# Deeper prefetch of gathered token tiles in the expert phase, with semaphores in place of Pool drains

A Trainium2 kernel in raw Bass, reviewed for correctness before it was run.

## The reference

~~~python
import numpy as np
import jax
import jax.numpy as jnp
def _softmax(x, axis=-1):
    return jax.nn.softmax(x, axis=axis)
def _gelu(x):
    return jax.nn.gelu(x, approximate=True)
def _silu(x):
    return jax.nn.silu(x)
def _sigmoid(x):
    return jax.nn.sigmoid(x)
def _layernorm(x, axis=-1, eps=1e-05):
    m = jnp.mean(x, axis=axis, keepdims=True)
    v = jnp.var(x, axis=axis, keepdims=True)
    return (x - m) / jnp.sqrt(v + eps)
def _scatter_add(tgt, idx, src, axis=0):
    return tgt.at[idx].add(src)
def _segment_sum(src, seg, n):
    return jax.ops.segment_sum(src, seg, n)
kernel_name = 'mk_flamingo_gated_d1_seqx_r4_5b22e5'
def setup_inputs(seed: int=0):
    np.random.seed(seed)
    _w = jnp.asarray
    def _rec_inputs():
        import jax
        import jax.numpy as jnp
        _rk = jax.random.key(seed)
        x = -0.000125 + 0.9999 * jax.random.normal(jax.random.fold_in(_rk, 1), (4, 512, 512), jnp.float32)
        _lenS = 512 - jax.random.randint(jax.random.fold_in(_rk, 7), (4,), 0, max(1, 512 // 4) + 1, jnp.int32)
        _lenS2 = 512 - jax.random.randint(jax.random.fold_in(_rk, 8), (4,), 0, max(1, 512 // 4) + 1, jnp.int32)
        fside_BxS2xS2_0 = -3.05549e-07 + 0.0199987 * jax.random.normal(jax.random.fold_in(_rk, 11), (4, 512, 512), jnp.float32)
        _ctx_1024P = jax.random.normal(jax.random.fold_in(_rk, 12), (4, 16, 256), jnp.float32)
        _ctx_1024c = jax.random.dirichlet(jax.random.fold_in(_rk, 512), 0.3 * jnp.ones((16,), jnp.float32), (4, 512))
        _ctx_1024t = jnp.einsum('bsk,bkd->bsd', _ctx_1024c, _ctx_1024P)
        _ctx_1024t = _ctx_1024t * jax.lax.rsqrt(jnp.mean(jnp.square(_ctx_1024t)) + 1e-12) * 0.953939
        ctx_1024 = 6.82029e-06 + 0.0200006 * (_ctx_1024t + 0.3 * jax.random.normal(jax.random.fold_in(_rk, 612), (4, 512, 256), jnp.float32))
        _g = jax.random.normal(jax.random.fold_in(_rk, 9001), (2, 1), jnp.float32)
        _g = jnp.sign(_g) * jnp.maximum(jnp.abs(_g), 1.0) + (_g == 0) * 1.0
        g_xattn = _g[0]
        g_ffn = _g[1]
        return (x, fside_BxS2xS2_0, ctx_1024, g_xattn, g_ffn)
    x, fside_BxS2xS2_0, ctx_1024, g_xattn, g_ffn = _rec_inputs()
    def _L0_xattn_setup():
        import jax, jax.numpy as jnp
        import numpy as np
        EPS = 1e-06
        QMAX = 127.0
        def _smooth_quant_linear(x, w):
            amax_x = jnp.max(jnp.abs(x), axis=0)
            amax_w = jnp.max(jnp.abs(w), axis=0)
            s = jnp.sqrt(jnp.maximum(amax_x, EPS) / jnp.maximum(amax_w, EPS))
            s = jnp.maximum(s, EPS)
            xs = x / s
            ws = w * s
            x_scale = jnp.maximum(jnp.max(jnp.abs(xs), axis=-1, keepdims=True), EPS) / QMAX
            w_scale = jnp.maximum(jnp.max(jnp.abs(ws), axis=-1, keepdims=True), EPS) / QMAX
            x_q = jnp.clip(jnp.round(xs / x_scale), -QMAX, QMAX)
            w_q = jnp.clip(jnp.round(ws / w_scale), -QMAX, QMAX)
            return x_q @ w_q.T * x_scale * w_scale.T
        def _expert_forward(xe, guw, dw):
            h = _smooth_quant_linear(xe, guw)
            gate, up = jnp.split(h, 2, axis=-1)
            a = jax.nn.silu(gate) * up
            return _smooth_quant_linear(a, dw)
        key = jax.random.key(seed)
        k1, k2, k3 = jax.random.split(key, 3)
        E, T, D, I = (8, 512, 512, 256)
        x = jax.random.normal(k1, (E, T, D), dtype=jnp.float32)
        gate_up_weight = jax.random.normal(k2, (E, 2 * I, D), dtype=jnp.float32) * 0.02
        down_weight = jax.random.normal(k3, (E, D, I), dtype=jnp.float32) * 0.02
        return {'x': x, 'gate_up_weight': gate_up_weight, 'down_weight': down_weight}
    _L0_xattn_all = _L0_xattn_setup()
    _L0_xattn_in = {k: v for k, v in _L0_xattn_all.items() if k in ()}
    del _L0_xattn_all
    def _L0_ffn_setup():
        import jax, jax.numpy as jnp
        import numpy as np
        TOP_K = 2
        key = jax.random.key(seed)
        ks = jax.random.split(key, 5)
        B, T, C, E, F = (2, 512, 512, 8, 256)
        scale = 0.02
        return {'x': jax.random.normal(ks[0], (B, T, C), jnp.float32), 'w_router': jax.random.normal(ks[1], (C, E), jnp.float32) * scale, 'w1': jax.random.normal(ks[2], (E, C, F), jnp.float32) * scale, 'w3': jax.random.normal(ks[3], (E, C, F), jnp.float32) * scale, 'w2': jax.random.normal(ks[4], (E, F, C), jnp.float32) * scale}
    _L0_ffn_all = _L0_ffn_setup()
    _L0_ffn_in = {k: v for k, v in _L0_ffn_all.items() if k in ('w_router', 'w1', 'w3', 'w2')}
    del _L0_ffn_all
    return {'x': x, 'fside_BxS2xS2_0': fside_BxS2xS2_0, 'ctx_1024': ctx_1024, 'g_xattn': g_xattn, 'g_ffn': g_ffn, 'L0_ffn_w_router': _L0_ffn_in['w_router'], 'L0_ffn_w1': _L0_ffn_in['w1'], 'L0_ffn_w3': _L0_ffn_in['w3'], 'L0_ffn_w2': _L0_ffn_in['w2']}
def reference(x, fside_BxS2xS2_0, ctx_1024, g_xattn, g_ffn, L0_ffn_w_router, L0_ffn_w1, L0_ffn_w3, L0_ffn_w2):
    import jax
    import jax.numpy as jnp
    def _L0_xattn_ref(x, gate_up_weight, down_weight):
        import jax, jax.numpy as jnp
        import numpy as np
        EPS = 1e-06
        QMAX = 127.0
        def _smooth_quant_linear(x, w):
            amax_x = jnp.max(jnp.abs(x), axis=0)
            amax_w = jnp.max(jnp.abs(w), axis=0)
            s = jnp.sqrt(jnp.maximum(amax_x, EPS) / jnp.maximum(amax_w, EPS))
            s = jnp.maximum(s, EPS)
            xs = x / s
            ws = w * s
            x_scale = jnp.maximum(jnp.max(jnp.abs(xs), axis=-1, keepdims=True), EPS) / QMAX
            w_scale = jnp.maximum(jnp.max(jnp.abs(ws), axis=-1, keepdims=True), EPS) / QMAX
            x_q = jnp.clip(jnp.round(xs / x_scale), -QMAX, QMAX)
            w_q = jnp.clip(jnp.round(ws / w_scale), -QMAX, QMAX)
            return x_q @ w_q.T * x_scale * w_scale.T
        def _expert_forward(xe, guw, dw):
            h = _smooth_quant_linear(xe, guw)
            gate, up = jnp.split(h, 2, axis=-1)
            a = jax.nn.silu(gate) * up
            return _smooth_quant_linear(a, dw)
        return jax.vmap(_expert_forward)(x, gate_up_weight, down_weight)
    def _L0_ffn_ref(x, w_router, w1, w3, w2):
        import jax, jax.numpy as jnp
        import numpy as np
        TOP_K = 2
        B, T, C = x.shape
        xt = x.reshape(-1, C)
        N = xt.shape[0]
        E = w_router.shape[1]
        logits = xt @ w_router
        top_vals, top_idx = jax.lax.top_k(logits, TOP_K)
        probs = jax.nn.softmax(top_vals.astype(jnp.float32), axis=1).astype(xt.dtype)
        w = jnp.zeros((N, E), xt.dtype).at[jnp.arange(N)[:, None], top_idx].add(probs)
        g = jnp.einsum('nc,ecf->enf', xt, w1)
        u = jnp.einsum('nc,ecf->enf', xt, w3)
        h = jax.nn.silu(g) * u
        outs = jnp.einsum('enf,efc->enc', h, w2)
        y = jnp.einsum('enc,ne->nc', outs, w)
        return y.reshape(B, T, C)
    x = x + jnp.tanh(g_xattn[0]) * _L0_xattn_ref(_layernorm(x, axis=-1), fside_BxS2xS2_0, ctx_1024)
    x = x + jnp.tanh(g_ffn[0]) * _L0_ffn_ref(_layernorm(x, axis=-1), L0_ffn_w_router, L0_ffn_w1, L0_ffn_w3, L0_ffn_w2)
    return x
_drawn_inputs = setup_inputs
def setup_inputs(seed=0):
    import zlib
    import numpy as np
    out = dict(_drawn_inputs(seed))
    spreads = {}
    factors = {'L0_ffn_w_router': 2.792}
    for name, (base, spread) in spreads.items():
        noise = np.random.default_rng([zlib.crc32(name.encode()), seed]).standard_normal(out[name].shape)
        drawn = base * np.exp(spread * noise) if base else spread * noise
        out[name] = jnp.asarray(drawn.astype(out[name].dtype))
    for name, factor in factors.items():
        out[name] = (out[name] * factor).astype(out[name].dtype)
    return out
~~~

## The kernel before

This version passed the check below.

Parts that the change does not touch are left out, as marked.

~~~python
from contextlib import ExitStack
import numpy as np
import concourse.bass as bass
from concourse import mybir
P = 128
B, T, D, F1 = 4, 512, 512, 256
E, F = 8, 256
O1 = 2 * F1
NT = T // P
CD, CF = D // P, F1 // P
NTOK = B * T
CH = NTOK // P
TILES = (2 * NTOK + E * (P - 1)) // P
TCOLS = TILES + 1
ROW = D + 16
EPS = 1e-6
QMAX = 127.0
LN_EPS = 1e-5
MAGIC = 1.5 * 2.0 ** 23
XS, WS, HS = 2.0 ** 8, 2.0 ** 8, 2.0 ** 6
C_ID, C_TID, C_G1, C_P, C_MAG, C_NMAG, C_HALF, C_NHALF, C_EPS, C_END = 0, 128, 256, 256 + TCOLS, 298, 299, 300, 304, 308, 312
H_ID, H_TRI, H_ONE, H_PRE, H_SUM, H_IOTA, H_END = 0, 128, 256, 384, 512, 520, 648
def constant_tables():
    p = np.arange(P)
    ie = np.arange(CH * E)
    f = np.zeros((P, C_END), np.float32)
    f[:, C_ID:C_ID + P] = np.eye(P)
    f[:, C_TID:C_TID + P] = (ie // E)[None, :] * P + p[:, None]
    f[:, C_G1:C_G1 + TCOLS] = np.arange(TCOLS)[None, :] + 1
    f[:, C_P] = p
    f[:, C_MAG], f[:, C_NMAG] = MAGIC, -MAGIC
# ... lines 32 to 34 left out
    h[:, H_ID:H_ID + P] = np.eye(P)
    h[:, H_TRI:H_TRI + P] = p[:, None] < p[None, :]
    h[:, H_ONE:H_ONE + P] = 1.0
    same = (ie % E)[:, None] == (ie % E)[None, :]
    h[:, H_PRE:H_PRE + P] = same & ((ie // E)[:, None] < (ie // E)[None, :])
    h[:, H_SUM:H_SUM + E] = (ie % E)[:, None] == np.arange(E)[None, :]
    h[:, H_IOTA:H_IOTA + P] = p[None, :]
    return f, h
RING = 6
USES = ([("w", c) for c in range(CD)] + [("d", c) for c in range(CF)] + [("x", c) for c in range(CD)]
        + [("s", 0), ("r", 0)] + [("xq", c) for c in range(CD)] + [("wq", c) for c in range(CD)] + [("ws", 0)]
        + [("a", c) for c in range(CF)] + [("s2", 0), ("r2", 0)] + [("dq", c) for c in range(CF)] + [("ds", 0)]
        + [("aq", c) for c in range(CF)] + [("y", i) for i in range(NT)] + [("l", 0), ("l", 1)])
assert len(USES) % RING == 0
PLACE = {u: (n % RING, n // RING + 1) for n, u in enumerate(USES)}
ROUND = len(USES) // RING
def build(nc, x, guw, dww, gx, gf, wr, w1, w3, w2, cf, ch, out):
    f32, f16, bf16 = mybir.dt.float32, mybir.dt.float16, mybir.dt.bfloat16
    i32, u32 = mybir.dt.int32, mybir.dt.uint32
    ALU, ACT, AX = mybir.AluOpType, mybir.ActivationFunctionType, mybir.AxisListType
    ctx = ExitStack()
    with ctx:
        def sb(name, shape, dt=f32):
            return ctx.enter_context(nc.sbuf_tensor(name, shape, dt))
        def sem(name):
            return ctx.enter_context(nc.semaphore(name))
# ... lines 61 to 65 left out
        rows = nc.dram_tensor("rows", [NTOK, ROW], i32).ap()
# ... lines 67 to 82 left out
        def carve(shape, dt=f32):
# ... lines 84 to 86 left out
            at[0] += size
            assert at[0] <= arena_words, at[0]
            if dt is not f32:
                v = v.bitcast(dt)
            if len(shape) == 2:
                v = v.rearrange("p (a b) -> p a b", a=shape[0])
            if len(shape) == 3:
                v = v.rearrange("p (a b c) -> p a b c", a=shape[0], b=shape[1])
            return v
        x_in = [carve([NT, D]) for _ in range(2)]
        w_in = [carve([O1 // P, D]) for _ in range(2)]
# ... lines 98 to 102 left out
        wqT = carve([CD, O1], bf16)
        aqT = carve([CF, T], bf16)
        dqT = carve([CF, D], bf16)
        s_row = carve([D])
        s2_row = carve([F1])
        wsc_row = carve([O1])
        dsc_row = carve([D])
        parts_words = carve([NT, D], i32)
        parts = parts_words.rearrange("p i d -> p (i d)").bitcast(f16).rearrange("p (i h d) -> p i h d", i=NT, h=2)
        x2T = hb.rearrange("p i (c t) -> p i c t", c=CD)
        stage_w = [carve([1024]) for _ in range(3)]
        at[0] = 0
        onehot = carve([E, P], f16)
        tile_eq = carve([CH * E, TCOLS], f16)
        wtab = carve([CH, 16])
        xg = [carve([ROW], i32) for _ in range(2)]
        xT = [carve([2 * CD, P], f16) for _ in range(2)]
        sil = [carve([F]) for _ in range(2)]
        hf = [carve([F]) for _ in range(2)]
        hp = [carve([2, F], f16) for _ in range(2)]
        hT = [carve([2 * F // P, P], f16) for _ in range(2)]
        yo = [carve([D]) for _ in range(2)]
        slots = carve([TCOLS], u32)
        zero_u = carve([1], u32)
        idx_g, idx_s = carve([2], u32), carve([2], u32)
        wcols = carve([TCOLS])
        gate_cell = carve([1])
        texp = carve([TCOLS], i32)
        tcol = carve([TCOLS], i32)
        rt = [carve([CH, E]) for _ in range(14)]
        rs1 = [carve([CH]) for _ in range(8)]
        r8 = [carve([E]) for _ in range(6)]
        rT = [carve([TCOLS]) for _ in range(4)]
        rc = carve([TCOLS, E])
        tot_sb = carve([P], f16)
        mask16 = carve([CH * E], f16)
        ident = consts[:, C_ID:C_ID + P]
        ident16 = consth[:, H_ID:H_ID + P]
        mag, nmag = consts[:, C_MAG:C_MAG + 1], consts[:, C_NMAG:C_NMAG + 1]
        bns = small[:, 0:24].rearrange("p (i s) -> p i s", i=NT)
# ... lines 143 to 156 left out
        bank = [ctx.enter_context(nc.psum_tensor(f"bank{n}", [P, 512], f32)) for n in range(8)]
# ... lines 158 to 168 left out
        xs_done, xsc_done, xq_done = sem("xs_done"), sem("xsc_done"), sem("xq_done")
        wsc_done, wq_done = sem("wsc_done"), sem("wq_done")
        h_done, silu_done, a_done = sem("h_done"), sem("silu_done"), sem("a_done")
        ratio2_done, sqrt2_done, s2_done, s2row_done = sem("ratio2_done"), sem("sqrt2_done"), sem("s2_done"), sem("s2row_done")
        as_done, asc_done, aq_done = sem("as_done"), sem("asc_done"), sem("aq_done")
        ds_done, dsc_done, dq_done = sem("ds_done"), sem("dsc_done"), sem("dq_done")
        x1_done, x1_st = sem("x1_done"), [sem("x1_st0"), sem("x1_st1")]
        bn2_done, mv2_done, rstd2_done, x2_done = sem("bn2_done"), sem("mv2_done"), sem("rstd2_done"), sem("x2_done")
        hi_done, lo_done, parts_st, x2T_done = sem("hi_done"), sem("lo_done"), sem("parts_st"), sem("x2T_done")
        tanh_done, wscaled, w_hi, w_lo = sem("tanh_done"), sem("wscaled"), sem("w_hi"), sem("w_lo")
        r_step, r_exp, r_tot, r_totsb, r_pre = sem("r_step"), sem("r_exp"), sem("r_tot"), sem("r_totsb"), sem("r_pre")
        oh_ready, oh_used, eq_ready, slots_ps, slots_ready = (sem("oh_ready"), sem("oh_used"), sem("eq_ready"),
                                                              sem("slots_ps"), sem("slots_ready"))
        drm_done, r_mask, r_diff, r_wtab, r_tables = sem("drm_done"), sem("r_mask"), sem("r_diff"), sem("r_wtab"), sem("r_tables")
        yo_free = sem("yo_free")
        wtab_st, gate_open = sem("wtab_st"), sem("gate_open")
        gathered, xT_ps, xT_sb, wcol_done = sem("gathered"), sem("xT_ps"), sem("xT_sb"), sem("wcol_done")
        gu_ready, sil_ready, hf_ready = sem("gu_ready"), sem("sil_ready"), sem("hf_ready")
        hhi_ready, hlo_ready, hT_ps, hT_sb = sem("hhi_ready"), sem("hlo_ready"), sem("hT_ps"), sem("hT_sb")
        y_ps, y_sb, scattered = sem("y_ps"), sem("y_sb"), sem("scattered")
        def full(eng, b, use):
            r, n = PLACE[use]
            eng.wait_ge(ring_full[r], b * ROUND + n)
            return bank[r]
        def vacant(eng, b, use):
            r, n = PLACE[use]
            eng.wait_ge(ring_free[r], b * ROUND + n)
            return bank[r]
        def taken(eng, b, use):
            r, n = PLACE[use]
            eng.wait_ge(ring_free[r], b * ROUND + n + 1)
        def made(ins, use):
            ins.then_inc(ring_full[PLACE[use][0]], 1)
        def read(ins, use):
            ins.then_inc(ring_free[PLACE[use][0]], 1)
        def batches(eng, body):
            with eng.Fori(0, B // 2) as turn:
                for par in range(2):
                    body(turn * 2 + par, par)
        def tiles(eng, body):
            body(0, 0)
            with eng.Fori(0, (TILES - 3) // 2) as turn:
                body(turn * 2 + 1, 1)
                body(turn * 2 + 2, 0)
            body(TILES - 2, 1)
            body(TILES - 1, 0, last=True)
        def nth(v, g):
            return v[:, g:g + 1] if isinstance(g, int) else v[:, bass.ds(g, 1)]
        def route(dve):
            n = [0]
            def step(ins):
                n[0] += 1
                ins.then_inc(r_step, 1)
                dve.wait_ge(r_step, n[0])
            def over_experts(v):
                return v.unsqueeze(2).to_broadcast([P, CH, E])
            first = consts[:, C_TID:C_TID + 1]
            lg = logits[:, :, :]
            (pref, eq, first1, l2, eq2, first2, mask, w, pad, rank, q, pb, g1, tmp) = rt
            m1, k1, m2, k2, d, p2, p1, den = rs1
            taken(dve, B - 1, ("l", 0))
# ... lines 230 to 250 left out
            dve.wait_ge(r_tot, 1)
            nc.vector.tensor_copy(tot_sb, bank[0][:, 0:P]).then_inc(r_totsb, 1)
            dve.wait_ge(r_exp, 1)
            step(nc.vector.tensor_scalar(den, p2, 1.0, None, ALU.add))
# ... lines 255 to 286 left out
            per = CH * E // 4
            tiles1 = consts[:, C_G1:C_G1 + TCOLS]
            for k in range(4):
                nc.vector.tensor_tensor(tile_eq[:, k * per:(k + 1) * per, :],
                                        tiles1.unsqueeze(1).to_broadcast([P, per, TCOLS]),
                                        g1f[:, k * per:(k + 1) * per].unsqueeze(2).to_broadcast([P, per, TCOLS]),
                                        ALU.is_equal).then_inc(eq_ready, 1)
            pbf = pb.rearrange("p a b -> p (a b)")
            iota = consth[:, H_IOTA:H_IOTA + P]
            tokens = consts[:, C_TID:C_TID + P]
            with dve.Fori(0, CH) as i:
                for e in range(E):
                    dve.wait_ge(oh_used, i * E + e + 1)
                    nc.vector.tensor_scalar(onehot[:, e, :], iota, pbf[:, bass.ds(i * E + e, 1)],
                                            tokens[:, bass.ds(i * E + e, 1)],
                                            ALU.is_equal, ALU.mult).then_inc(oh_ready, 1)
            over, cnt, cl, padg = rT
            tiles1_e = tiles1.unsqueeze(2).to_broadcast([P, TCOLS, E])
            step(nc.vector.tensor_tensor(rc, tiles1_e, incl.unsqueeze(1).to_broadcast([P, TCOLS, E]), ALU.is_gt))
            step(nc.vector.tensor_reduce(cnt, rc, AX.X, ALU.add))
            step(nc.vector.tensor_scalar(cl, cnt, float(E - 1), None, ALU.min))
            step(nc.vector.tensor_copy(texp, cl))
            step(nc.vector.tensor_scalar(cnt, cnt, float(D), None, ALU.add))
            nc.vector.tensor_copy(tcol, cnt).then_inc(r_tables, 1)
            dve.wait_ge(r_tables, 1)
            step(nc.vector.tensor_scalar(over, tiles1, incl[:, E - 1:E], consts[:, C_P:C_P + 1], ALU.is_gt, ALU.mult))
            dve.wait_ge(slots_ps, 1)
            nc.vector.tensor_tensor(slots, over, bank[3][:, 0:TCOLS], ALU.add).then_inc(slots_ready, 1)
        def experts_vector(dve):
            def x_to_sbuf(g, s):
                col = dve.value_load(nth(tcol[0:1, :], g), min_val=D, max_val=D + E)
                dve.wait_ge(xT_ps, g + 1)
                nc.vector.tensor_copy(xT[s].rearrange("p a b -> p (a b)").bitcast(i32),
                                      bank[s][:, :].bitcast(i32)).then_inc(xT_sb, 1)
                nc.vector.tensor_copy(nth(wcols, g), xg[s].bitcast(f32)[:, bass.ds(col, 1)]).then_inc(wcol_done, 1)
            def h_tile(g, s):
                dve.wait_ge(sil_ready, g + 1)
                nc.vector.scalar_tensor_tensor(hf[s], bank[2 + s][:, F:2 * F], HS / (XS * WS), sil[s],
                                               ALU.mult, ALU.mult).then_inc(hf_ready, 1)
                dve.wait_ge(hhi_ready, g + 1)
                nc.vector.tensor_tensor(hp[s][:, 1, :], hf[s], hp[s][:, 0, :], ALU.subtract).then_inc(hlo_ready, 1)
            def hT_tile(g, s):
                dve.wait_ge(hT_ps, g + 1)
                nc.vector.tensor_copy(hT[s].rearrange("p a b -> p (a b)").bitcast(i32),
                                      bank[4 + s][:, 0:F].bitcast(i32)).then_inc(hT_sb, 1)
            def tile(g, s, last=False):
                hT_tile(g, s)
                if not last:
                    x_to_sbuf(g + 2, s)
                    h_tile(g + 1, 1 - s)
            x_to_sbuf(0, 0)
            x_to_sbuf(1, 1)
            h_tile(0, 0)
            tiles(dve, tile)
        block = ctx.enter_context(nc.Block())
        @block.sync
        def _(sp):
            sp.dma_start(consts[:, :], cf).then_inc(const_in, 16)
            def load_batch(b):
                if b >= 2:
                    sp.wait_ge(x1_st[b % 2], 16 * NT * (b // 2))
                sp.dma_start(x_in[b % 2], x_v[b]).then_inc(x_ld[b % 2], 16)
                if b >= 2:
                    full(sp, b - 2, ("wq", CD - 1))
                sp.dma_start(w_in[b % 2], w_v[b]).then_inc(w_ld[b % 2], 16)
# ... lines 352 to 372 left out
            sp.dma_start(rows.rearrange("(c p) n -> p c n", p=P)[:, :, D:ROW],
                         wtab.rearrange("p c n -> p (c n)").bitcast(i32).rearrange("p (c n) -> p c n", c=CH)).then_inc(wtab_st, 16)
        @block.vector
        def _(dve):
# ... lines 377 to 393 left out
            def batch(b, par):
# ... lines 395 to 410 left out
                for c in range(CD):
                    taken(dve, b, ("w", c))
                nc.vector.tensor_scalar(winv, wmax, EPS, None, ALU.max).then_inc(inv_done, 1)
                for c in range(CF):
                    taken(dve, b, ("d", c))
                nc.vector.tensor_scalar(dinv, dmax, EPS, None, ALU.max).then_inc(inv_done, 1)
                dve.wait_ge(inv_done, b * 4 + 2)
                nc.vector.reciprocal(winv, winv).then_inc(inv_done, 1)
# ... lines 419 to 425 left out
                dve.wait_ge(sqrt_done, b + 1)
                nc.vector.tensor_scalar(sv, sv, EPS, None, ALU.max).then_inc(s_done, 1)
                dve.wait_ge(s_done, b * 2 + 1)
                nc.vector.reciprocal(rv, sv).then_inc(s_done, 1)
                ps = full(dve, b, ("r", 0))
                for i in range(NT):
                    ins = nc.vector.tensor_tensor(xn[:, i, :], xn[:, i, :], ps[:, :], ALU.mult)
                    if i < NT - 1:
                        ins.then_inc(xs_done, 1)
                    else:
                        read(ins, ("r", 0))
                dve.wait_ge(xs_done, b * NT + NT - 1)
                taken(dve, b, ("r", 0))
                nc.vector.tensor_reduce(xrm, xn[:, :, :], AX.X, ALU.max, apply_absolute_value=True).then_inc(xs_done, 1)
                row_scale(b, xrm, xsc, xiv, xs_done, b * NT + NT, xsc_done)
                dve.wait_ge(xsc_done, b * 2 + 2)
# ... lines 442 to 444 left out
                for j in range(O1 // P):
                    dve.wait_ge(ws_done, b * NT + j + 1)
                    nc.vector.tensor_reduce(wrm[:, j:j + 1], wi[:, j, :], AX.X, ALU.max,
                                            apply_absolute_value=True).then_inc(wrm_done, 1)
                row_scale(b, wrm, wsc, wiv, wrm_done, b * 4 + 4, wsc_done)
                taken(dve, b, ("ws", 0))
# ... lines 451 to 463 left out
                dve.wait_ge(sqrt2_done, b + 1)
                nc.vector.tensor_scalar(s2v, s2v, EPS, None, ALU.max).then_inc(s2_done, 1)
                dve.wait_ge(s2_done, b * 2 + 1)
                nc.vector.reciprocal(r2v, s2v).then_inc(s2_done, 1)
                ps = full(dve, b, ("r2", 0))
                for i in range(NT):
                    ins = nc.vector.tensor_tensor(ab[:, i, :], ab[:, i, :], ps[:, 0:F1], ALU.mult)
                    if i < NT - 1:
                        ins.then_inc(as_done, 1)
                    else:
                        read(ins, ("r2", 0))
                dve.wait_ge(as_done, b * NT + NT - 1)
                taken(dve, b, ("r2", 0))
                nc.vector.tensor_reduce(arm, ab[:, :, :], AX.X, ALU.max, apply_absolute_value=True).then_inc(as_done, 1)
                row_scale(b, arm, asc, aiv, as_done, b * NT + NT, asc_done)
                dve.wait_ge(asc_done, b * 2 + 2)
# ... lines 480 to 482 left out
                dve.wait_ge(ds_done, b * NT + NT)
                nc.vector.tensor_reduce(drm, d_in, AX.X, ALU.max, apply_absolute_value=True).then_inc(drm_done, 1)
                row_scale(b, drm, dsc, div, drm_done, b + 1, dsc_done)
                taken(dve, b, ("ds", 0))
# ... lines 487 to 514 left out
        def _(act):
# ... lines 516 to 536 left out
            def batch(b, par):
# ... lines 538 to 557 left out
                for c in range(CF):
                    quantized(b, ("dq", c), dqT[:, c, :])
                from_ring(b, ("ds", 0), dsc_row)
                for c in range(CF):
                    quantized(b, ("aq", c), aqT[:, c, :])
                for i in range(NT):
                    act.wait_ge(x1_done, b * NT + i + 1)
                    act.dma_start(out_v[bass.ds(b, 1), :, i, :].rearrange("a p d -> (a p) d"),
                                  x_in[par][:, i, :]).then_inc(x1_st[par], 16)
                act.wait_ge(parts_st, b * 16 + 1)
# ... lines 568 to 570 left out
                for i in range(NT):
                    ps = full(act, b, ("y", i))
                    read(nc.scalar.activation(x2T[:, i, :, :].rearrange("p c t -> p (c t)"), ps[:, :],
                                              ACT.Copy), ("y", i))
                for h in range(2):
                    ps = full(act, b, ("l", h))
                    read(nc.scalar.activation(logits[:, bass.ds(b * NT + 2 * h, 2), :],
                                              ps[:, 0:2 * E].rearrange("p (i e) -> p i e", i=2), ACT.Copy), ("l", h))
                act.wait_ge(lo_done, b * NT + NT)
                act.dma_start(rows_v[bass.ds(b, 1), :, :, 0:D].rearrange("a p i n -> (a p) i n"),
                              parts_words).then_inc(parts_st, 16)
                expert_parts(b, 1)
            batches(act, batch)
            act.wait_ge(r_diff, 1)
            nc.scalar.activation(rs1[5], rs1[4], ACT.Exp).then_inc(r_exp, 1)
            def silu_high(g, s):
                act.wait_ge(gu_ready, g + 1)
                nc.scalar.activation(sil[s], bank[2 + s][:, 0:F], ACT.Silu, scale=1.0 / (XS * WS)).then_inc(sil_ready, 1)
                act.wait_ge(hf_ready, g + 1)
                nc.scalar.activation(hp[s][:, 0, :], hf[s], ACT.Copy).then_inc(hhi_ready, 1)
            def tile(g, s, last=False):
                if not last:
                    silu_high(g + 1, 1 - s)
                act.wait_ge(y_ps, g + 1)
                if not isinstance(g, int) or g >= 1:
                    act.wait_ge(yo_free, g)
                act.wait_ge(wcol_done, g + 1)
                nc.scalar.activation(yo[s], bank[6 + s][:, :], ACT.Copy, scale=nth(wcols, g)).then_inc(y_sb, 1)
            silu_high(0, 0)
            tiles(act, tile)
        @block.gpsimd
        def _(pool):
            half, nhalf = consts[:, C_HALF:C_HALF + 4], consts[:, C_NHALF:C_NHALF + 4]
            pool.wait_ge(const_in, 16 * 5)
            def inverse_root(b, var, var_done, out_, done):
                pool.wait_ge(var_done, b * NT + NT)
                nc.gpsimd.tensor_tensor(out_, var, consts[:, C_EPS:C_EPS + NT], ALU.add).then_inc(done, 1)
                pool.wait_ge(done, b * 2 + 1)
                nc.gpsimd.tensor_tensor(out_, out_, nhalf, ALU.pow).then_inc(done, 1)
            def low_parts(e):
                for k in range(3):
                    pool.wait_ge(w_hi, e * 3 + k + 1)
                    pool.wait_ge(wscaled, e * 3 + k + 1)
                    c = CD if k < 2 else F // P
                    if k < 2:
                        both = w13[:, bass.ds(e, 1), :, :, k * F:(k + 1) * F].rearrange("p e c h f -> p (e c) h f")
                    else:
                        both = wdn[:, bass.ds(e, 1), :, :, :].rearrange("p e c h f -> p (e c) h f")
                    nc.gpsimd.tensor_tensor(both[:, :, 1, :], stage_w[k].rearrange("p (c f) -> p c f", c=c),
                                            both[:, :, 0, :], ALU.subtract).then_inc(w_lo, 1)
            def batch(b, par):
                inverse_root(b, mv[:, :, 1], mv_done, rstd, rstd_done)
                pool.wait_ge(ratio_done, b + 1)
                nc.gpsimd.tensor_tensor(sv, ratio, half, ALU.pow).then_inc(sqrt_done, 1)
                taken(pool, b, ("s", 0))
                for j in range(O1 // P):
                    nc.gpsimd.tensor_tensor(w_in[par][:, j, :], w_in[par][:, j, :], s_row, ALU.mult).then_inc(ws_done, 1)
                low_parts(b * 2)
                pool.wait_ge(ratio2_done, b + 1)
                nc.gpsimd.tensor_tensor(s2v, ratio2, half[:, 0:CF], ALU.pow).then_inc(sqrt2_done, 1)
                taken(pool, b, ("s2", 0))
                for j in range(D // P):
                    nc.gpsimd.tensor_tensor(d_in[:, j, :], d_in[:, j, :], s2_row, ALU.mult).then_inc(ds_done, 1)
                inverse_root(b, mv2[:, :, 1], mv2_done, rstd2, rstd2_done)
                low_parts(b * 2 + 1)
            batches(pool, batch)
            pool.wait_ge(slots_ready, 1)
            nc.gpsimd.memset(zero_u, 0).then_inc(gate_open, 1)
            pool.wait_ge(wtab_st, 16)
            pool.wait_ge(parts_st, 1 + 16 * B)
            for par in range(2):
                pool.wait_ge(x1_st[par], 16 * NT * (B // 2))
            pool.wait_ge(gate_open, 1)
            def passed():
                return nc.gpsimd.tensor_tensor(gate_cell, consts[:, C_P:C_P + 1], consts[:, C_P:C_P + 1], ALU.mult)
            def gather(g, s):
                nc.gpsimd.tensor_copy(idx_g[:, s:s + 1], nth(slots, g))
                pool.drain()
                pool.indirect_dma_start(xg[s], None, rows, bass.IndirectOffsetOnAxis(idx_g[:, s:s + 1], 0)
                                        ).then_inc(gathered, 16)
            def tile(g, s, last=False):
                if not last:
                    pool.wait_ge(xT_ps, g + 1)
                    pool.wait_ge(wcol_done, g + 1)
                    passed()
                    gather(g + 2, s)
                pool.wait_ge(y_sb, g + 1 + 2)
                if isinstance(g, int) and g == 0:
                    passed()
                else:
                    pool.wait_ge(scattered, g * 16)
                    passed().then_inc(yo_free, 1)
                nc.gpsimd.tensor_copy(idx_s[:, s:s + 1], nth(slots, g))
                pool.drain()
                pool.indirect_dma_start(out_rows, bass.IndirectOffsetOnAxis(idx_s[:, s:s + 1], 0), yo[s], None,
                                        compute_op=ALU.add).then_inc(scattered, 16)
            gather(0, 0)
            gather(1, 1)
            tiles(pool, tile)
            pool.wait_ge(scattered, 16 * TILES)
        @block.tensor
        def _(pe):
            pe.wait_ge(const_in, 16 * 5)
            def spread(b, use, vec, n, at_=0):
                ps = vacant(pe, b, use)
                for c in range(n):
                    ins = nc.tensor.transpose(ps[:, c * P:(c + 1) * P], vec[:, c:c + 1].to_broadcast([P, P]), ident)
                made(ins, use)
            def turned(b, use, src, c, waits=None):
                ps = vacant(pe, b, use)
                for i in range(NT):
                    if waits:
                        waits(i)
                    ins = nc.tensor.transpose(ps[:, i * P:(i + 1) * P], src[:, i, c * P:(c + 1) * P], ident)
                made(ins, use)
            def batch(b, par):
                xi, wi = x_in[par], w_in[par]
# ... lines 688 to 693 left out
                for c in range(CD):
                    turned(b, ("x", c), xn, c, (lambda i: pe.wait_ge(xn_done, b * NT + i + 1)) if c == 0 else None)
                pe.wait_ge(s_done, b * 2 + 1)
                spread(b, ("s", 0), sv, CD)
                pe.wait_ge(s_done, b * 2 + 2)
                spread(b, ("r", 0), rv, CD)
                for c in range(CD):
                    turned(b, ("xq", c), xn, c, (lambda i: pe.wait_ge(xq_done, b * NT + i + 1)) if c == 0 else None)
                for c in range(CD):
                    turned(b, ("wq", c), wi, c, (lambda i: pe.wait_ge(wq_done, b * NT + i + 1)) if c == 0 else None)
                spread(b, ("ws", 0), wsc, O1 // P)
                for c in range(CD):
                    taken(pe, b, ("xq", c))
                    taken(pe, b, ("wq", c))
                for i in range(NT):
                    pe.wait_ge(prod_free[i % 2], b * 4 + i // 2 + 1)
                    for c in range(CD):
                        ins = nc.tensor.matmul(bank[6 + i % 2][:, :], xqT[:, c, i * P:(i + 1) * P], wqT[:, c, :],
                                               start=c == 0, stop=c == CD - 1)
                    ins.then_inc(prod_full[i % 2], 1)
                for c in range(CF):
                    turned(b, ("a", c), ab, c, (lambda i: pe.wait_ge(a_done, b * NT + i + 1)) if c == 0 else None)
                pe.wait_ge(s2_done, b * 2 + 2)
                spread(b, ("s2", 0), s2v, CF)
                spread(b, ("r2", 0), r2v, CF)
                for c in range(CF):
                    turned(b, ("dq", c), d_in, c, (lambda i: pe.wait_ge(dq_done, b * NT + i + 1)) if c == 0 else None)
                spread(b, ("ds", 0), dsc, D // P)
                for c in range(CF):
                    turned(b, ("aq", c), ab, c, (lambda i: pe.wait_ge(aq_done, b * NT + i + 1)) if c == 0 else None)
                for c in range(CF):
                    taken(pe, b, ("dq", c))
                    taken(pe, b, ("aq", c))
                for i in range(NT):
                    pe.wait_ge(prod_free[i % 2], b * 4 + 2 + i // 2 + 1)
                    for c in range(CF):
                        ins = nc.tensor.matmul(bank[6 + i % 2][:, :], aqT[:, c, i * P:(i + 1) * P], dqT[:, c, :],
                                               start=c == 0, stop=c == CF - 1)
                    ins.then_inc(prod_full[i % 2], 1)
                for i in range(NT):
                    pe.wait_ge(x2_done, b * NT + i + 1)
                    ps = vacant(pe, b, ("y", i))
                    for c in range(CD):
                        ins = nc.tensor.transpose(ps[:, c * P:(c + 1) * P], xn[:, i, c * P:(c + 1) * P], ident)
                    made(ins, ("y", i))
                for h in range(2):
                    ps = vacant(pe, b, ("l", h))
                    for i in (2 * h, 2 * h + 1):
                        taken(pe, b, ("y", i))
                        for c in range(CD):
                            ins = nc.tensor.matmul(ps[:, (i % 2) * E:(i % 2 + 1) * E], x2T[:, i, c, :], router[:, c, :],
                                                   start=c == 0, stop=c == CD - 1)
                    made(ins, ("l", h))
            batches(pe, batch)
            mask_h = mask16
            pe.wait_ge(r_mask, 1)
            nc.tensor.matmul(bank[0][:, 0:P], mask_h, consth[:, H_ONE:H_ONE + P], start=True, stop=True).then_inc(r_tot, 1)
            pe.wait_ge(r_totsb, 1)
            nc.tensor.matmul(bank[1][:, 0:P], consth[:, H_TRI:H_TRI + P], mask_h, start=True, stop=False)
            nc.tensor.matmul(bank[1][:, 0:P], tot_sb, consth[:, H_PRE:H_PRE + P], start=False, stop=True)
            nc.tensor.matmul(bank[2][:, 0:E], tot_sb, consth[:, H_SUM:H_SUM + E], start=True, stop=True).then_inc(r_pre, 1)
            pe.wait_ge(eq_ready, 4)
            def place_tokens(i, first=False, last=False):
                for e in range(E):
                    k = i * E + e
                    pe.wait_ge(oh_ready, k + 1)
                    rhs = tile_eq[:, k, :] if isinstance(k, int) else tile_eq[:, bass.ds(k, 1), :].rearrange("p k t -> p (k t)")
                    end = last and e == E - 1
                    nc.tensor.matmul(bank[3][:, 0:TCOLS], onehot[:, e, :], rhs, start=first and e == 0,
                                     stop=end).then_inc(slots_ps if end else oh_used, 1)
            place_tokens(0, first=True)
            with pe.Fori(1, CH - 1) as i:
                place_tokens(i)
            place_tokens(CH - 1, last=True)
            pe.wait_ge(r_tables, 1)
            def turn_x(g, s):
                ps = bank[s][:, :].bitcast(f16)
                pe.wait_ge(gathered, g * 16 + 16)
                for j in range(2 * CD):
                    ins = nc.tensor.transpose(ps[:, j * P:(j + 1) * P], xg[s][:, 0:D].bitcast(f16)[:, j * P:(j + 1) * P], ident16)
                ins.then_inc(xT_ps, 1)
            def three(ps, lhs, rhs, chunks):
                for c in range(chunks):
                    nc.tensor.matmul(ps, lhs(0, c), rhs(c, 0), start=c == 0, stop=False)
                    nc.tensor.matmul(ps, lhs(0, c), rhs(c, 1), start=False, stop=False)
                for c in range(chunks):
                    ins = nc.tensor.matmul(ps, lhs(1, c), rhs(c, 0), start=False, stop=c == chunks - 1)
                return ins
            def expert_of(g):
                return pe.value_load(nth(texp[0:1, :], g), min_val=0, max_val=E - 1)
            def gate_up(g, s):
                e = expert_of(g)
                pe.wait_ge(xT_sb, g + 1)
                three(bank[2 + s][:, :], lambda h, c: xT[s][:, h * CD + c, :],
                      lambda c, h: w13[:, bass.ds(e, 1), c, h, :].rearrange("p e f -> p (e f)"), CD).then_inc(gu_ready, 1)
            def turn_h(g, s):
                ps = bank[4 + s][:, 0:F].bitcast(f16)
                pe.wait_ge(hhi_ready, g + 1)
                pe.wait_ge(hlo_ready, g + 1)
                for h in range(2):
                    for c in range(F // P):
                        j = h * (F // P) + c
                        ins = nc.tensor.transpose(ps[:, j * P:(j + 1) * P], hp[s][:, h, c * P:(c + 1) * P], ident16)
                ins.then_inc(hT_ps, 1)
            def down(g, s):
                e = expert_of(g)
                pe.wait_ge(hT_sb, g + 1)
                pe.wait_ge(y_sb, g + 1)
                three(bank[6 + s][:, :], lambda h, c: hT[s][:, h * (F // P) + c, :],
                      lambda c, h: wdn[:, bass.ds(e, 1), c, h, :].rearrange("p e f -> p (e f)"), F // P).then_inc(y_ps, 1)
            def tile(g, s, last=False):
                if not last:
                    gate_up(g + 1, 1 - s)
                turn_h(g, s)
                if not last:
                    turn_x(g + 2, s)
                down(g, s)
            turn_x(0, 0)
            turn_x(1, 1)
            gate_up(0, 0)
            tiles(pe, tile)
_INS = ["x", "fside_BxS2xS2_0", "ctx_1024", "g_xattn", "g_ffn", "L0_ffn_w_router", "L0_ffn_w1", "L0_ffn_w3", "L0_ffn_w2"]
def kernel(**inputs):
    import concourse.bacc as bacc
    from concourse.bass_utils import run_bass_kernel_spmd
    nc = bacc.Bacc("TRN2", target_bir_lowering=False, num_devices=1)
    arrays, args = {}, []
    tables = dict(zip(("table_f32", "table_f16"), constant_tables()))
    for name in _INS + list(tables):
        a = np.ascontiguousarray(tables[name] if name in tables else inputs[name])
        arrays[f"in_{name}"] = a
        args.append(nc.dram_tensor(f"in_{name}", a.shape, mybir.dt.from_np(a.dtype), kind="ExternalInput").ap())
    args.append(nc.dram_tensor("out_0", (B, T, D), mybir.dt.float32, kind="ExternalOutput").ap())
    build(nc, *args)
    r = run_bass_kernel_spmd(nc, [arrays], core_ids=[0])
    return r.results[0]["out_0"]
~~~

## The change

The expert phase gathers token rows by indirect DMA on the Pool queue. The change raises the prefetch depth from two tiles to four: it gives `xg` and `idx_g` one slot per in-flight gather, unrolls the tile loop by `AHEAD`, and adds a table column for the extra gather past the end. It also replaces the `pool.drain()` before each indirect DMA with a completion semaphore on the index copy, and prepares the scatter index before the result tile is waited for. `exists` replaces the `last` flag, so the tail skips work for tiles that do not exist.

~~~diff
--- before.py
+++ after.py
@@ -10,9 +10,11 @@
 CD, CF = D // P, F1 // P
 NTOK = B * T
 CH = NTOK // P
 TILES = (2 * NTOK + E * (P - 1)) // P
-TCOLS = TILES + 1
+AHEAD = 4
+TCOLS = TILES + 2
+assert (TILES - 3) % AHEAD == 0
 ROW = D + 16
 EPS = 1e-6
 QMAX = 127.0
 LN_EPS = 1e-5
@@ -114,18 +116,18 @@
         at[0] = 0
         onehot = carve([E, P], f16)
         tile_eq = carve([CH * E, TCOLS], f16)
         wtab = carve([CH, 16])
-        xg = [carve([ROW], i32) for _ in range(2)]
+        xg = [carve([ROW], i32) for _ in range(AHEAD)]
         xT = [carve([2 * CD, P], f16) for _ in range(2)]
         sil = [carve([F]) for _ in range(2)]
         hf = [carve([F]) for _ in range(2)]
         hp = [carve([2, F], f16) for _ in range(2)]
         hT = [carve([2 * F // P, P], f16) for _ in range(2)]
         yo = [carve([D]) for _ in range(2)]
         slots = carve([TCOLS], u32)
         zero_u = carve([1], u32)
-        idx_g, idx_s = carve([2], u32), carve([2], u32)
+        idx_g, idx_s = carve([AHEAD], u32), carve([2], u32)
         wcols = carve([TCOLS])
         gate_cell = carve([1])
         texp = carve([TCOLS], i32)
         tcol = carve([TCOLS], i32)
@@ -180,9 +182,9 @@
         oh_ready, oh_used, eq_ready, slots_ps, slots_ready = (sem("oh_ready"), sem("oh_used"), sem("eq_ready"),
                                                               sem("slots_ps"), sem("slots_ready"))
         drm_done, r_mask, r_diff, r_wtab, r_tables = sem("drm_done"), sem("r_mask"), sem("r_diff"), sem("r_wtab"), sem("r_tables")
         yo_free = sem("yo_free")
-        wtab_st, gate_open = sem("wtab_st"), sem("gate_open")
+        wtab_st, gate_open, idx_g_done, idx_s_done = sem("wtab_st"), sem("gate_open"), sem("idx_g_done"), sem("idx_s_done")
         gathered, xT_ps, xT_sb, wcol_done = sem("gathered"), sem("xT_ps"), sem("xT_sb"), sem("wcol_done")
         gu_ready, sil_ready, hf_ready = sem("gu_ready"), sem("sil_ready"), sem("hf_ready")
         hhi_ready, hlo_ready, hT_ps, hT_sb = sem("hhi_ready"), sem("hlo_ready"), sem("hT_ps"), sem("hT_sb")
         y_ps, y_sb, scattered = sem("y_ps"), sem("y_sb"), sem("scattered")
@@ -206,13 +208,15 @@
                 for par in range(2):
                     body(turn * 2 + par, par)
         def tiles(eng, body):
             body(0, 0)
-            with eng.Fori(0, (TILES - 3) // 2) as turn:
-                body(turn * 2 + 1, 1)
-                body(turn * 2 + 2, 0)
-            body(TILES - 2, 1)
-            body(TILES - 1, 0, last=True)
+            with eng.Fori(0, (TILES - 3) // AHEAD) as turn:
+                for k in range(1, AHEAD + 1):
+                    body(turn * AHEAD + k, k % AHEAD)
+            body(TILES - 2, (TILES - 2) % AHEAD)
+            body(TILES - 1, (TILES - 1) % AHEAD)
+        def exists(g):
+            return not isinstance(g, int) or g < TILES
         def nth(v, g):
             return v[:, g:g + 1] if isinstance(g, int) else v[:, bass.ds(g, 1)]
         def route(dve):
             n = [0]
@@ -312,14 +316,15 @@
             step(nc.vector.tensor_scalar(over, tiles1, incl[:, E - 1:E], consts[:, C_P:C_P + 1], ALU.is_gt, ALU.mult))
             dve.wait_ge(slots_ps, 1)
             nc.vector.tensor_tensor(slots, over, bank[3][:, 0:TCOLS], ALU.add).then_inc(slots_ready, 1)
         def experts_vector(dve):
-            def x_to_sbuf(g, s):
+            def x_to_sbuf(g, q):
+                s = q % 2
                 col = dve.value_load(nth(tcol[0:1, :], g), min_val=D, max_val=D + E)
                 dve.wait_ge(xT_ps, g + 1)
                 nc.vector.tensor_copy(xT[s].rearrange("p a b -> p (a b)").bitcast(i32),
                                       bank[s][:, :].bitcast(i32)).then_inc(xT_sb, 1)
-                nc.vector.tensor_copy(nth(wcols, g), xg[s].bitcast(f32)[:, bass.ds(col, 1)]).then_inc(wcol_done, 1)
+                nc.vector.tensor_copy(nth(wcols, g), xg[q].bitcast(f32)[:, bass.ds(col, 1)]).then_inc(wcol_done, 1)
             def h_tile(g, s):
                 dve.wait_ge(sil_ready, g + 1)
                 nc.vector.scalar_tensor_tensor(hf[s], bank[2 + s][:, F:2 * F], HS / (XS * WS), sil[s],
                                                ALU.mult, ALU.mult).then_inc(hf_ready, 1)
@@ -328,13 +333,14 @@
             def hT_tile(g, s):
                 dve.wait_ge(hT_ps, g + 1)
                 nc.vector.tensor_copy(hT[s].rearrange("p a b -> p (a b)").bitcast(i32),
                                       bank[4 + s][:, 0:F].bitcast(i32)).then_inc(hT_sb, 1)
-            def tile(g, s, last=False):
-                hT_tile(g, s)
-                if not last:
-                    x_to_sbuf(g + 2, s)
-                    h_tile(g + 1, 1 - s)
+            def tile(g, q):
+                hT_tile(g, q % 2)
+                if exists(g + 2):
+                    x_to_sbuf(g + 2, (q + 2) % AHEAD)
+                if exists(g + 1):
+                    h_tile(g + 1, (q + 1) % 2)
             x_to_sbuf(0, 0)
             x_to_sbuf(1, 1)
             h_tile(0, 0)
             tiles(dve, tile)
@@ -587,10 +593,11 @@
                 act.wait_ge(gu_ready, g + 1)
                 nc.scalar.activation(sil[s], bank[2 + s][:, 0:F], ACT.Silu, scale=1.0 / (XS * WS)).then_inc(sil_ready, 1)
                 act.wait_ge(hf_ready, g + 1)
                 nc.scalar.activation(hp[s][:, 0, :], hf[s], ACT.Copy).then_inc(hhi_ready, 1)
-            def tile(g, s, last=False):
-                if not last:
+            def tile(g, q):
+                s = q % 2
+                if exists(g + 1):
                     silu_high(g + 1, 1 - s)
                 act.wait_ge(y_ps, g + 1)
                 if not isinstance(g, int) or g >= 1:
                     act.wait_ge(yo_free, g)
@@ -642,32 +649,34 @@
                 pool.wait_ge(x1_st[par], 16 * NT * (B // 2))
             pool.wait_ge(gate_open, 1)
             def passed():
                 return nc.gpsimd.tensor_tensor(gate_cell, consts[:, C_P:C_P + 1], consts[:, C_P:C_P + 1], ALU.mult)
-            def gather(g, s):
-                nc.gpsimd.tensor_copy(idx_g[:, s:s + 1], nth(slots, g))
-                pool.drain()
-                pool.indirect_dma_start(xg[s], None, rows, bass.IndirectOffsetOnAxis(idx_g[:, s:s + 1], 0)
+            def gather(g, q):
+                nc.gpsimd.tensor_copy(idx_g[:, q:q + 1], nth(slots, g)).then_inc(idx_g_done, 1)
+                pool.wait_ge(idx_g_done, g + 1)
+                passed()
+                pool.indirect_dma_start(xg[q], None, rows, bass.IndirectOffsetOnAxis(idx_g[:, q:q + 1], 0)
                                         ).then_inc(gathered, 16)
-            def tile(g, s, last=False):
-                if not last:
+            def tile(g, q):
+                s = q % 2
+                if exists(g + AHEAD):
                     pool.wait_ge(xT_ps, g + 1)
                     pool.wait_ge(wcol_done, g + 1)
-                    passed()
-                    gather(g + 2, s)
+                    gather(g + AHEAD, q)
+                nc.gpsimd.tensor_copy(idx_s[:, s:s + 1], nth(slots, g)).then_inc(idx_s_done, 1)
+                pool.wait_ge(idx_s_done, g + 1)
                 pool.wait_ge(y_sb, g + 1 + 2)
                 if isinstance(g, int) and g == 0:
                     passed()
                 else:
                     pool.wait_ge(scattered, g * 16)
                     passed().then_inc(yo_free, 1)
-                nc.gpsimd.tensor_copy(idx_s[:, s:s + 1], nth(slots, g))
-                pool.drain()
                 pool.indirect_dma_start(out_rows, bass.IndirectOffsetOnAxis(idx_s[:, s:s + 1], 0), yo[s], None,
                                         compute_op=ALU.add).then_inc(scattered, 16)
-            gather(0, 0)
-            gather(1, 1)
+            for g in range(AHEAD):
+                gather(g, g)
             tiles(pool, tile)
+            pool.wait_ge(gathered, 16 * TCOLS)
             pool.wait_ge(scattered, 16 * TILES)
         @block.tensor
         def _(pe):
             pe.wait_ge(const_in, 16 * 5)
@@ -765,13 +774,13 @@
             with pe.Fori(1, CH - 1) as i:
                 place_tokens(i)
             place_tokens(CH - 1, last=True)
             pe.wait_ge(r_tables, 1)
-            def turn_x(g, s):
-                ps = bank[s][:, :].bitcast(f16)
+            def turn_x(g, q):
+                ps = bank[q % 2][:, :].bitcast(f16)
                 pe.wait_ge(gathered, g * 16 + 16)
                 for j in range(2 * CD):
-                    ins = nc.tensor.transpose(ps[:, j * P:(j + 1) * P], xg[s][:, 0:D].bitcast(f16)[:, j * P:(j + 1) * P], ident16)
+                    ins = nc.tensor.transpose(ps[:, j * P:(j + 1) * P], xg[q][:, 0:D].bitcast(f16)[:, j * P:(j + 1) * P], ident16)
                 ins.then_inc(xT_ps, 1)
             def three(ps, lhs, rhs, chunks):
                 for c in range(chunks):
                     nc.tensor.matmul(ps, lhs(0, c), rhs(c, 0), start=c == 0, stop=False)
@@ -800,14 +809,15 @@
                 pe.wait_ge(hT_sb, g + 1)
                 pe.wait_ge(y_sb, g + 1)
                 three(bank[6 + s][:, :], lambda h, c: hT[s][:, h * (F // P) + c, :],
                       lambda c, h: wdn[:, bass.ds(e, 1), c, h, :].rearrange("p e f -> p (e f)"), F // P).then_inc(y_ps, 1)
-            def tile(g, s, last=False):
-                if not last:
+            def tile(g, q):
+                s = q % 2
+                if exists(g + 1):
                     gate_up(g + 1, 1 - s)
                 turn_h(g, s)
-                if not last:
-                    turn_x(g + 2, s)
+                if exists(g + 2):
+                    turn_x(g + 2, (q + 2) % AHEAD)
                 down(g, s)
             turn_x(0, 0)
             turn_x(1, 1)
             gate_up(0, 0)
~~~

## The check

The check is the build for the chip, then a run in the instruction-level simulator with its race detector on. The run must end, and the outputs must be finite and agree with the reference within bounds. The ways it can end:

A. it passes
B. a data race: two accesses to the same memory (SBUF, PSUM or DRAM) that nothing orders, a PSUM bank conflict among them
C. a semaphore race: a wait that different increments can meet, or an increment or clear that is not ordered with a wait and can change what the wait sees
D. deadlock or hang: instructions wait on each other for ever, whether the build finds the cycle, the simulator stops, or the run times out
E. NaN or inf turns up in an output or on the way
F. wrong values: finite, but they differ from the reference by more than the check allows
G. a read of memory that was never written or still holds another tile's data, or an access out of bounds
H. the build refuses the kernel: no space, an operand or instruction that the hardware rules do not allow, or a check of the builder such as low-precision accumulation
I. the chip stops the program with an error

## The review, before the run

**Tile and gather counts.** `TILES` = (4096 + 1016) // 128 = 39, so `TCOLS` is 41 and (39 − 3) % 4 = 0. `tiles` runs 0, then 9 turns of 4 (1 to 36), then 37 with phase 1 and 38 with phase 2. Every phase equals g % 4.

Symbolic trips always call `gather(g + AHEAD, q)`, up to 40. Trips 37 and 38 skip it. That makes 41 gathers (0 to 40), matching `wait_ge(gathered, 16 * TCOLS)`. The highest column read from `slots` is 40, which is in bounds.

**Tables.** `C_P` becomes 256 + 41 = 297, just below `C_MAG` = 298. Columns 39 and 40 match no tile, so `over` fills them with p. The two spare gathers therefore read valid rows.

`tile_eq` rows are now 82 bytes, so odd rows start on a 2-byte boundary. The Trainium skill's SBUF page allows that for fp16.

**`xg[q]` reuse.** Gather g+4 overwrites what `turn_x(g)` and the `wcols` copy of tile g read. Pool first waits `xT_ps` ≥ g+1 and `wcol_done` ≥ g+1, so both readers are done. Both semaphores reach 39 and Pool needs at most 37. The unread gathers 39 and 40 land in `xg[3]` and `xg[0]` after tiles 35 and 36 release them.

**`idx_g[:, q]` reuse.** The same `xT_ps` wait implies that gather g finished, so its index column is free. The new value reaches the DMA through `.then_inc(idx_g_done, 1)` and `wait_ge(idx_g_done, g + 1)`. Gathers are issued in order 0 to 40, so the counts agree.

**`idx_s[:, s]` reuse.** The copy now precedes this tile's `scattered` wait. The previous user is scatter g−2. Tile g−1 already waited `scattered` ≥ 16(g−1), which covers scatters 0 to g−2. Only one scatter is ever in flight, so that count is exact.

**`yo` and `yo_free`.** Increments and waits are unchanged. The scatter still follows `wait_ge(y_sb, g + 1 + 2)` and `wait_ge(scattered, g * 16)`.

**Deadlock.** Pool tile g needs only `turn_x(g)` and `wcols(g)` before its gather. PE tile g needs gather g+2, issued in Pool tile g−2 or the preamble. No cycle is added. At the tail PE, DVE and ACT all stop at tile 38: `turn_x(38)` and `x_to_sbuf(38)` run in trip 36, while `gate_up(38)`, `h_tile(38)` and `silu_high(38)` run in trip 37.

**PSUM.** Banks are still chosen by parity (`bank[q % 2]`, `s = q % 2`). The order `gate_up`, `turn_h`, `turn_x`, `down` is unchanged.

**Arena.** The expert overlay grows from about 11,220 to about 12,360 words. The visible first-phase carves alone exceed 17,000, so the assert holds. `onehot`, `tile_eq` and `wtab` still lie over `x_in`. `rt` and its neighbours move about 1,100 words. The first-phase tensors there appear finished before the last logits are evacuated, but some carve lines and part of `route` are hidden.

**Doubtful places.** Four gathers can share `gathered`. The Trainium skill's DMA page warns that partial waits on a shared semaphore can pass early. The earlier version already had two in flight with the same wait in `turn_x` and passed, so greater depth adds no new kind of ambiguity, unless the removed drains were what ordered them.

`passed()` rewrites `gate_cell` repeatedly, with no drain between writes. Between any two calls Pool issues an index copy and waits for its completion. With in-order completion on Pool the writes are ordered, and each lane rewrites its own partition.

The indirect DMA now follows `passed()` directly. It relies on the wait ahead of `passed()` holding back later Pool work, which is the natural reading.

**Numerics.** Arithmetic and accumulation order of real tiles are unchanged.

Least trusted: `gather`, where drain removal meets the shared `gathered` semaphore and the `gate_cell` rewrites.

A 0.70, B 0.11, C 0.07, D 0.03, E 0.01, F 0.03, G 0.02, H 0.02, I 0.01
Forecast: A.

## The result

The version failed with a semaphore race.

~~~text
SemaphoreRace: PE (I-2887) waits for semaphore $191 gathered >= 16, which can be met by Pool (I-1922) (incremented it to 16) and also by Pool (I-1934) (incremented it to 48): on hardware the wait may pass after either.
~~~

## The repair

A later version passed the same check. Against the failing version:

~~~diff
--- before.py
+++ after.py
@@ -178,19 +178,20 @@
         bn2_done, mv2_done, rstd2_done, x2_done = sem("bn2_done"), sem("mv2_done"), sem("rstd2_done"), sem("x2_done")
         hi_done, lo_done, parts_st, x2T_done = sem("hi_done"), sem("lo_done"), sem("parts_st"), sem("x2T_done")
         tanh_done, wscaled, w_hi, w_lo = sem("tanh_done"), sem("wscaled"), sem("w_hi"), sem("w_lo")
         r_step, r_exp, r_tot, r_totsb, r_pre = sem("r_step"), sem("r_exp"), sem("r_tot"), sem("r_totsb"), sem("r_pre")
         oh_ready, oh_used, eq_ready, slots_ps, slots_ready = (sem("oh_ready"), sem("oh_used"), sem("eq_ready"),
                                                               sem("slots_ps"), sem("slots_ready"))
         drm_done, r_mask, r_diff, r_wtab, r_tables = sem("drm_done"), sem("r_mask"), sem("r_diff"), sem("r_wtab"), sem("r_tables")
         yo_free = sem("yo_free")
         wtab_st, gate_open, idx_g_done, idx_s_done = sem("wtab_st"), sem("gate_open"), sem("idx_g_done"), sem("idx_s_done")
-        gathered, xT_ps, xT_sb, wcol_done = sem("gathered"), sem("xT_ps"), sem("xT_sb"), sem("wcol_done")
+        gathered = [sem(f"gathered{q}") for q in range(AHEAD)]
+        xT_ps, xT_sb, wcol_done = sem("xT_ps"), sem("xT_sb"), sem("wcol_done")
         gu_ready, sil_ready, hf_ready = sem("gu_ready"), sem("sil_ready"), sem("hf_ready")
         hhi_ready, hlo_ready, hT_ps, hT_sb = sem("hhi_ready"), sem("hlo_ready"), sem("hT_ps"), sem("hT_sb")
         y_ps, y_sb, scattered = sem("y_ps"), sem("y_sb"), sem("scattered")
         def full(eng, b, use):
             r, n = PLACE[use]
             eng.wait_ge(ring_full[r], b * ROUND + n)
             return bank[r]
         def vacant(eng, b, use):
             r, n = PLACE[use]
@@ -649,19 +650,19 @@
                 pool.wait_ge(x1_st[par], 16 * NT * (B // 2))
             pool.wait_ge(gate_open, 1)
             def passed():
                 return nc.gpsimd.tensor_tensor(gate_cell, consts[:, C_P:C_P + 1], consts[:, C_P:C_P + 1], ALU.mult)
             def gather(g, q):
                 nc.gpsimd.tensor_copy(idx_g[:, q:q + 1], nth(slots, g)).then_inc(idx_g_done, 1)
                 pool.wait_ge(idx_g_done, g + 1)
                 passed()
                 pool.indirect_dma_start(xg[q], None, rows, bass.IndirectOffsetOnAxis(idx_g[:, q:q + 1], 0)
-                                        ).then_inc(gathered, 16)
+                                        ).then_inc(gathered[q], 16)
             def tile(g, q):
                 s = q % 2
                 if exists(g + AHEAD):
                     pool.wait_ge(xT_ps, g + 1)
                     pool.wait_ge(wcol_done, g + 1)
                     gather(g + AHEAD, q)
                 nc.gpsimd.tensor_copy(idx_s[:, s:s + 1], nth(slots, g)).then_inc(idx_s_done, 1)
                 pool.wait_ge(idx_s_done, g + 1)
                 pool.wait_ge(y_sb, g + 1 + 2)
@@ -669,19 +670,20 @@
                     passed()
                 else:
                     pool.wait_ge(scattered, g * 16)
                     passed().then_inc(yo_free, 1)
                 pool.indirect_dma_start(out_rows, bass.IndirectOffsetOnAxis(idx_s[:, s:s + 1], 0), yo[s], None,
                                         compute_op=ALU.add).then_inc(scattered, 16)
             for g in range(AHEAD):
                 gather(g, g)
             tiles(pool, tile)
-            pool.wait_ge(gathered, 16 * TCOLS)
+            for q in range(AHEAD):
+                pool.wait_ge(gathered[q], 16 * ((TCOLS - 1 - q) // AHEAD + 1))
             pool.wait_ge(scattered, 16 * TILES)
         @block.tensor
         def _(pe):
             pe.wait_ge(const_in, 16 * 5)
             def spread(b, use, vec, n, at_=0):
                 ps = vacant(pe, b, use)
                 for c in range(n):
                     ins = nc.tensor.transpose(ps[:, c * P:(c + 1) * P], vec[:, c:c + 1].to_broadcast([P, P]), ident)
                 made(ins, use)
@@ -771,19 +773,19 @@
                     nc.tensor.matmul(bank[3][:, 0:TCOLS], onehot[:, e, :], rhs, start=first and e == 0,
                                      stop=end).then_inc(slots_ps if end else oh_used, 1)
             place_tokens(0, first=True)
             with pe.Fori(1, CH - 1) as i:
                 place_tokens(i)
             place_tokens(CH - 1, last=True)
             pe.wait_ge(r_tables, 1)
             def turn_x(g, q):
                 ps = bank[q % 2][:, :].bitcast(f16)
-                pe.wait_ge(gathered, g * 16 + 16)
+                pe.wait_ge(gathered[q], (g - q) * (16 // AHEAD) + 16)
                 for j in range(2 * CD):
                     ins = nc.tensor.transpose(ps[:, j * P:(j + 1) * P], xg[q][:, 0:D].bitcast(f16)[:, j * P:(j + 1) * P], ident16)
                 ins.then_inc(xT_ps, 1)
             def three(ps, lhs, rhs, chunks):
                 for c in range(chunks):
                     nc.tensor.matmul(ps, lhs(0, c), rhs(c, 0), start=c == 0, stop=False)
                     nc.tensor.matmul(ps, lhs(0, c), rhs(c, 1), start=False, stop=False)
                 for c in range(chunks):
                     ins = nc.tensor.matmul(ps, lhs(1, c), rhs(c, 0), start=False, stop=c == chunks - 1)
~~~

## Why

**The fault.** All gathers count on one semaphore. The increment is `).then_inc(gathered, 16)` in `gather`, and the wait that depends on it is `pe.wait_ge(gathered, g * 16 + 16)` in `turn_x`. The change lets four gathers be outstanding on that semaphore, through `for g in range(AHEAD): gather(g, g)`.

**The arithmetic.** Only g = 0 gives a wait of 0 * 16 + 16 = 16, so the PE wait in the message is `turn_x(0, 0)`. The semaphore starts at 0 and each gather adds 16, so the first increment takes it to 16 and the third to 48.

Pool issues gathers 0 to 3 with no wait on `gathered` between them. Inside `gather` it waits only on `idx_g_done`, which says that the index copy is done and says nothing about the DMA. Gather 4 must wait `xT_ps` ≥ 1, which follows `turn_x(0, 0)`, so the increments in play before that wait are those of gathers 0 to 3. If they are counted in issue order, the increment to 48 is that of gather 2.

Nothing holds gather 2 back until PE has seen gather 0, so the wait for 16 may be met by either. In the steady state the same kind of overlap remains: before gather g+4 Pool has waited in tile g−1 for that tile's result on `y_sb`, which PE's `down` produces after `turn_x(g + 1)`, and nothing that Pool has waited for shows that gather g+3 has landed, so gathers g+3 and g+4 are free to be in flight together.

The Trainium skill's DMA page gives the meaning on hardware. Sixteen engines post their increments separately, so a count of 16 can be made of pieces of several DMAs. The wait then does not show that `xg[0]` has landed.

**What the repair does.** It declares `gathered = [sem(f"gathered{q}") for q in range(AHEAD)]` and increments `gathered[q]`. PE waits `(g - q) * (16 // AHEAD) + 16`, which for g = q + 4n is 16n + 16, the count after that slot's gather n + 1.

The next gather on slot q is issued only after `pool.wait_ge(xT_ps, g + 1)`. PE raises that after its wait on the same slot, so one increment alone can meet each wait. This is a cure: each wait now shows that its own gather landed.

The closing loop keeps the totals. Slot 0 has 11 gathers and slots 1, 2 and 3 have 10 each, 41 in all. Splitting `xT_ps, xT_sb, wcol_done` onto its own line is only tidying. Every other changed line belongs to the cure.

The repaired version keeps `AHEAD` at 4, brings back no drain, and leaves `passed()` and the `idx_g_done` and `idx_s_done` waits as they were. It passed, so none of those is refused by itself.

**What is not settled.** The version before also shared one semaphore between two gathers, with `pool.drain()` ahead of each, and passed. The change raised the depth and removed the drains together, and no run separates them. Nor does the message say why it names 48 and not 32. Keeping the shared semaphore with the drains restored, or with a depth of two and no drains, was not run.

## On a chip

The fault could do harm on a chip. The Trainium skill's DMA page reports a trn2 test program in which two in-flight DMAs shared a semaphore and freshly landed data was read partly stale, until each buffer had its own semaphore. Here PE could transpose an `xg` slot before its gather had fully landed; no chip run of this kernel is shown.

## The review in hindsight

The review found the cause and the rule, then set them aside: "The earlier version already had two in flight with the same wait in `turn_x` and passed, so greater depth adds no new kind of ambiguity, unless the removed drains were what ordered them."

It assumed that a pass at depth two with drains carries over to depth four without them, and it left its own "unless" open. C received only 0.07.

The code would have shown the hazard. `gather` waits for `idx_g_done` and for nothing that follows a DMA's end, and the preamble runs it four times. Listing the increments that can reach `gathered` before `turn_x(0, 0)` gives 16, 32, 48 and 64, all of which satisfy a wait for 16. The same listing for the version before gives 16 and 32, and that version passed, so the listing by itself does not give the verdict.

Another closing leaned on the same wait. "The same `xT_ps` wait implies that gather g finished" is true only if `gathered` ≥ 16(g+1) identifies gather g, which it does not in this version.

The counts of tiles and gathers, the single scatter in flight and the `gate_cell` ordering gave no trouble, and apart from the closing wait on `gathered` those lines are unchanged in the passing version. The place named as least trusted, `gather` with its shared semaphore, was the right one.

## What to carry to other kernels

When a change deepens a DMA prefetch, list for each partial wait every increment that can be issued before the waiter has passed it. If more than one meets the threshold and nothing makes the later DMA start only after the earlier one has landed, give each in-flight slot its own semaphore and let the slot's next DMA depend on the waiter having passed and on every reader of the slot being done. A semaphore on the index copy orders the start of a DMA, not its end. A pass at a smaller depth, with other ordering instructions in place, does not clear the shared count at a greater one.
